# A change to a kernel

A Trainium2 kernel in raw Bass. Each change is traced through the code before it is run; then its result is given, and at the end why.

## The inputs

From the reference program:

~~~python
kernel_name = 'mk_flamingo_gated_d1_seqx_r8_361fb1'
~~~

The reference program's inputs, by name, type and shape:

~~~text
x: float32 [8, 128, 512]
ctx_4096: float32 [8, 128, 512]
mask_BxSxS2_bk0: bool [8, 128, 128]
g_xattn: float32 [1]
g_ffn: float32 [1]
L0_xattn_position_bias: float32 [32, 128, 128]
L0_xattn_ln_weight: float32 [512]
L0_xattn_w_q: float32 [4096, 512]
L0_xattn_w_k: float32 [4096, 512]
L0_xattn_w_v: float32 [4096, 512]
L0_xattn_w_out: float32 [512, 4096]
L0_ffn_W_base: float32 [512, 512]
L0_ffn_b_base: float32 [512]
L0_ffn_W_router: float32 [8, 512]
L0_ffn_A: float32 [8, 16, 512]
L0_ffn_B: float32 [8, 512, 16]
~~~

## The kernel

This version passes the check below. Parts that the changes do not touch are left out, as marked.

~~~python
from contextlib import ExitStack
import concourse.bass as bass
from concourse import mybir
F32 = mybir.dt.float32
F32R = mybir.dt.float32r
BF16 = mybir.dt.bfloat16
U8 = mybir.dt.uint8
U32 = mybir.dt.uint32
ALU = mybir.AluOpType
ACT = mybir.ActivationFunctionType
AX = mybir.AxisListType
P = 128
B = 8
D = 512
DC = D // P
H = 32
HALF = B // 2
W = HALF * P
PAIRS = H // 2
STEPS = 4 * PAIRS
E = 8
R = 16
ER = E * R
LW = ER + E
EPS = 1e-5
SCALING = 32 / R
MASKED = 1e30
WARM_UP = 30
M1, M2, M3, M4, M5, M6, M7 = range(7)
VORD = (M1, M2, M5, M6, M7, M3, M4)
UORD = (M1, M2, M6, M5, M7, M3, M4)
NP = 7
GROUPS = 4
HT = ((0, 0), (1, 1), (0, 1), (1, 0))
STEP_OF = {ht: j for j, ht in enumerate(HT)}
SLOT_PRODUCTS = ((2, 2), (1, 2), (2, 2), (1, 2))
WRING = 4
VRING = 5
ORING = 4
EARLY = 5
EARLY_PAIRS = 3
LAST_PAIRS = 4
ROUTE_SHIFTED = 3
ROUTE_STEPS = 19
X_SPLITS = {(2, 1): (0,), (2, 2): (1,), (2, 3): (2,), (2, 4): (3,), (2, 5): (4,), (2, 6): (5,), (3, 0): (6,)}
def flamingo_block(nc, x, ctx_t, mask, gates, bias, ln_w, w_qk, w_v, w_o, w_base, w_lora, w_up, b_base, out):
    v_dram = nc.dram_tensor("v_spill", (PAIRS, 2, 2, P, HALF, P), F32, kind="Internal").ap()
    at_dram = nc.dram_tensor("at_spill", (PAIRS, P, 2, 2, W), F32, kind="Internal").ap()
    stack = ExitStack()
    with stack:
        def sb(name, shape, dt=F32, on=stack):
            return on.enter_context(nc.sbuf_tensor(name, shape, dt))
        def sem(name):
            return stack.enter_context(nc.semaphore(name))
        mask8 = sb("mask8", [P, B, P], U8)
        mneg = sb("mneg", [P, B, P], BF16)
        ident = sb("ident", [P, P])
        allowed = sb("allowed", [P, B])
        lnw = sb("lnw", [P, DC])
        gate = sb("gate", [P, 2])
        tg = sb("tg", [P, 2])
        half_pow = sb("half_pow", [P, 2, HALF])
        stats = sb("stats", [P, B, 6])
        mv = sb("mv", [P, B, 2])
        scales = sb("scales", [P, 2, B])
        shift = sb("shift", [P, B])
        gated = sb("gated", [P, 2, B])
        nmax = sb("nmax", [P, HALF])
        sums = sb("sums", [P, HALF])
        rinv = sb("rinv", [P, HALF])
        expert = sb("expert", [P, E])
        first = ExitStack()
        with first:
            sb("x_pad0", [P, 9 * 2048], on=first)
            xs1 = sb("xs1", [P, HALF, D], on=first)
            sb("x_pad2", [P, 2048], on=first)
            x_raw = [sb("x_raw0", [P, HALF, D], on=first)]
            sb("x_pad1", [P, 2048], on=first)
            x_raw.append(sb("x_raw1", [P, HALF, D], on=first))
            tok = sb("tok", [P, 2 * DC * W], on=first)
            xs = sb("xs", [P, HALF, D], on=first)
            raw_v = sb("raw_v", [P, 2, 2, 2, W], on=first)
            wv = sb("wv", [P, 2, 2, 2, W], F32R, on=first)
            sv = sb("sv", [P, 2, 2, W], on=first)
            v_tmp = sb("v_tmp", [P, 2, HALF, W], on=first)
            stage = sb("stage", [P, HALF, HALF, P], on=first)
        second = ExitStack()
        cb, xb = {}, {}
# ... lines 89 to 106 left out
        with third:
# ... lines 108 to 113 left out
            sb("o_pad", [P, 1024], on=third)
            acc = sb("acc", [P, B, D], on=third)
            raw_base = sb("raw_base", [P, DC, D], on=third)
            base_hi = sb("base_hi", [P, DC, D], F32R, on=third)
# ... lines 118 to 121 left out
            raw_up = sb("raw_up", [P, D], on=third)
            up_hi = sb("up_hi", [P, D], F32R, on=third)
            up_lo = sb("up_lo", [P, D], F32R, on=third)
            bb = sb("bb", [P, D], on=third)
            xn = sb("xn", [P, 2, D], on=third)
            x1_hi = sb("x1_hi", [P, HALF, DC, P], F32R, on=third)
            x1_lo = sb("x1_lo", [P, HALF, DC, P], F32R, on=third)
            hw = sb("hw", [P, 2, P], on=third)
            hwt = sb("hwt", [P, 2, 2, P], F32R, on=third)
            lg = sb("lg", [P, 2, E], on=third)
            lmax = sb("lmax", [P, 2], on=third)
# ... lines 133 to 140 left out
        bank = [stack.enter_context(nc.psum_tensor(f"bank{n}", [P, W], F32)) for n in range(8)]
# ... lines 142 to 145 left out
        ps_o = [bank[6], bank[7], bank[0], bank[4], bank[5], bank[1], bank[2], bank[3]]
        ps_x1 = [ps_o[0], ps_o[1], ps_o[3], ps_o[4], ps_o[0], ps_o[1], ps_o[6], ps_o[7]]
        ps_lora = [ps_o[2], ps_o[5], ps_o[2], ps_o[5]]
        b11_in, a11_in, early_hi_ok, early_lo_ok = sem("b11_in"), sem("a11_in"), sem("early_hi_ok"), sem("early_lo_ok")
# ... lines 150 to 171 left out
        acc_ok, x1_ok, bn1_ok, mv1_ok, rstd1_ok, x1n_ok, x1b_ok = [
            sem(n) for n in ("acc_ok", "x1_ok", "bn1_ok", "mv1_ok", "rstd1_ok", "x1n_ok", "x1b_ok")]
# ... lines 174 to 176 left out
        hwt_ps, hwt_hi_ok, hwt_lo_ok, y_ps, y_ok = [sem(n) for n in ("hwt_ps", "hwt_hi_ok", "hwt_lo_ok", "y_ps", "y_ok")]
        stored = sem("stored")
# ... lines 179 to 181 left out
        def ctx_q(c, n):
            return ctx_raw[:, n, 2 * c:2 * c + 2, :]
        def x_q(c, n):
            return x_f[:, 2 * c:2 * c + 2, W * n:W * n + W]
        def token_source(quarter, m):
            return {M1: quarter(0, 0), M2: quarter(1, 0), M3: quarter(1, 1), M4: tt[1], M5: tt[0], M6: tt[1], M7: tt[0]}[m]
        def x_of(t):
            return x_raw[t // HALF][:, t % HALF, :]
        def by_chunk(weights):
            return weights.rearrange("p k (c n) -> p c k n", c=2)
        def by_pair(weights):
            return weights.rearrange("p c (k n) -> p c k n", k=2)
        def first_wv(c):
            return raw_v[:, 0, 0, :, 2 * P * c:2 * P * c + 2 * P]
        def first_split(n, c):
            return wv[:, 0, n, c, :].rearrange("p (k n) -> p k n", k=2)
        def raw_v_q(r, c):
            return raw_v[:, r, c, :, :]
        def wv_source(m):
            return {M1: raw_v_q(0, 0), M2: raw_v_q(0, 1), M3: sv[:, 1, :, :], M4: raw_v_q(1, 1),
                    M5: sv[:, 0, :, :], M6: sv[:, 1, :, :], M7: sv[:, 0, :, :]}[m]
        def raw_q(p, r, c):
            return raw[:, p % 2, r, :, c, :]
        def wq_source(p, m):
            return {M1: raw_q(p, 0, 0), M2: raw_q(p, 0, 1), M3: sq[:, 1, :, :], M4: raw_q(p, 1, 1),
                    M5: sq[:, 0, :, :], M6: sq[:, 1, :, :], M7: sq[:, 2, :, :]}[m]
        def cols(k):
            return slice(P * k, P * k + P)
        def v_evac(g, m, t):
            at = {M1: 0, M5: 1, M6: 2, M4: 3, M2: 0, M7: 1, M3: 2}[m]
            return (16 if m in (M1, M5, M6, M4) else 12) * g + 4 * at + t + 1
        def evac(p, m, w):
            at = {M1: 0, M6: 1, M5: 2, M4: 3, M2: 0, M7: 1, M3: 2}[m]
            return (8 if m in (M1, M5, M6, M4) else 6) * p + 2 * at + w + 1
        def unit_of(p, m):
            return NP * p + UORD.index(m)
        def three_passes(pe, dst, pairs, first=True, last=True):
            n, total = 0, 3 * len(pairs)
            for (l_hi, l_lo), (r_hi, r_lo) in pairs:
                for a, b in ((l_hi, r_hi), (l_hi, r_lo), (l_lo, r_hi)):
                    mm = pe.matmul(dst, a, b, start=first and n == 0, stop=last and n == total - 1, skip_group_check=True)
                    n += 1
            return mm
        STAGE_ORDER = (M2, M7, M3, M4)
        def stage_use(g, m):
            return 4 * g + STAGE_ORDER.index(m)
        def slot_products(s):
            if s < STEPS - 4:
                return SLOT_PRODUCTS[s % 4][0] + 1, SLOT_PRODUCTS[s % 4][1]
            return (1, 1) if s == STEPS - 4 else (0, 1)
        QUARTER = {M2: (0, 0), M7: (1, 1), M3: (0, 1), M4: (1, 0)}
        QSTEP = {m: STEP_OF[QUARTER[m]] for m in QUARTER}
        block = stack.enter_context(nc.Block())
        @block.sync
        def _(sp):
            def load_wv(g, r, c):
                own = w_v[4 * g + 2 * r:4 * g + 2 * r + 2, :, W * c:W * c + W]
                sp.dma_start(raw_v[:, r, c, :, :], own.rearrange("k p n -> p k n")).then_inc(wv_in[r][c], 16)
            def load_ctx(c, n):
                sp.dma_start(ctx_q(c, n), ctx_t[n, :, 2 * c:2 * c + 2, :]).then_inc(ctx_in[c, n], 16)
# ... lines 242 to 255 left out
            def store_v(g, m):
                r, n = QUARTER[m]
                for t in range(HALF):
                    if m == M4:
                        sp.wait_ge(va_ok, v_evac(g, m, t))
                    else:
                        sp.wait_ge(vd_ok, v_evac(g, m, t))
                    first_pair = 4 * g + 2 * r
                    dst = v_dram[first_pair:first_pair + 2, :, n, :, t, :].rearrange("q h p d -> p (q h) d")
                    sp.dma_start(dst, stage[:, t, :, :]).then_inc(v_stored[t], 16)
            def load_wq(p):
                for r in range(2):
                    sp.dma_start(raw[:, p % 2, r, :, :, :].rearrange("p w c n -> p (w c n)"),
                                 w_qk[2 * p + r, :, :]).then_inc(wq_in[p % 2][r], 16)
            def load_bias(p):
                sp.dma_start(bias_sb[:, p % 2, :, :], bias[p, :, :, :]).then_inc(bias_in[p % 2], 16)
            def load_v(s):
                h, n = HT[s % 4]
                sp.dma_start(v_sb[:, s % VRING, :, :], v_dram[s // 4, h, n, :, :, :]).then_inc(v_in[s % VRING], 16)
            for g in range(GROUPS):
                more = g + 1 < GROUPS
                store_v(g, M2)
                if more:
# ... lines 279 to 281 left out
                    load_wv(g + 1, 1, 0)
                else:
                    sp.wait_ge(xb_lo_ok, NP)
                    load_wq(0)
# ... lines 286 to 302 left out
            def load_o(q):
                for h in range(2):
                    if q:
                        sp.wait_ge(o_lo_ok, 4 * (q - 1) + 2 * h + 2)
                    sp.dma_start(raw_at[:, h, :], at_dram[q, :, h, :, :].rearrange("p t n -> p (t n)")).then_inc(o_in[h], 16)
                    sp.dma_start(raw_wo[:, h, :], w_o[q, :, D * h:D * h + D]).then_inc(o_in[h], 16)
            for p in range(PAIRS):
                if p + 2 < PAIRS:
                    sp.wait_ge(wq_lo_ok, NP * (p + 1))
                    load_wq(p + 2)
                for j in range(4):
                    s = 4 * p + j
                    h, n = HT[j]
                    sp.wait_ge(at_ok, s + 1)
                    sp.dma_start(at_dram[p, :, h, n, :], at_sb[:, s % 2, :]).then_inc(at_stored[s % 2], 16)
                    if s + VRING < STEPS:
                        sp.wait_ge(a_ps, s + 1)
                        load_v(s + VRING)
                    if j == 2 and p + 2 < PAIRS:
                        sp.wait_ge(bm_ok, 4 * p + 4)
                        load_bias(p + 2)
                    if (p, j) == (PAIRS - 2, 0):
                        sp.wait_ge(prod, 2 * (NP * (PAIRS - 1) + 1))
                        load_o(0)
                    if (p, j) == (PAIRS - 2, 1):
                        load_o(1)
                    if (p, j) == (PAIRS - 2, 3):
                        load_o(2)
                    if (p, j) == (PAIRS - 1, 1):
                        load_o(3)
            for n in range(2):
                sp.wait_ge(at_stored[n], 16 * STEPS // 2)
            load_o(4)
            sp.dma_start(acc[:, :, :], x).then_inc(x2_in, 16)
            load_o(5)
            sp.dma_start(raw_base[:, :, :].rearrange("p c n -> p (c n)"), w_base).then_inc(base_in, 16)
            load_o(6)
            sp.dma_start(raw_lora[:, :, :].rearrange("p c n -> p (c n)"), w_lora).then_inc(lora_in, 16)
            sp.dma_start(raw_up[:, :], w_up).then_inc(up_in, 16)
            sp.dma_start(bb[:, :], b_base).then_inc(bb_in, 16)
            for q in range(7, PAIRS):
                load_o(q)
            for t in range(B):
                sp.wait_ge(y_ok, t + 1)
                sp.dma_start(out[:, t, :], acc[:, t, :]).then_inc(stored, 16)
            sp.wait_ge(stored, 16 * B)
        @block.gpsimd
        def _(pool):
            pool.memset(ident[:, :], 0.0).then_inc(ident_zero, 1)
            pool.wait_ge(ident_zero, 1)
            pool.affine_select(out=ident[:, :], in_=ident[:, :], compare_op=ALU.not_equal, fill=1.0,
                               base=0, pattern=[[-1, P]], channel_multiplier=1).then_inc(ident_ok, 1)
            for e in range(E):
                pool.memset(expert[:, e:e + 1], float(e)).then_inc(consts_ok, 1)
            pool.memset(half_pow[:, :, :], -0.5).then_inc(consts_ok, 1)
            steps = [0]
            def link(op):
                op.then_inc(pool_chain, 1)
                steps[0] += 1
                pool.wait_ge(pool_chain, steps[0])
            def token_sum(n, quarter, ok, lo_ok):
                if n == 1:
                    pool.tensor_tensor(tt[0], quarter(0, 1), quarter(0, 0), ALU.subtract).then_inc(ok, 1)
                if n == 2:
                    pool.wait_ge(ok, 1)
                    pool.tensor_tensor(tt[1], quarter(1, 1), tt[0], ALU.subtract).then_inc(ok, 1)
                if n == 3:
                    pool.wait_ge(ok, 2)
                    pool.wait_ge(lo_ok, VORD.index(M5) + 1)
                    pool.tensor_tensor(tt[0], quarter(1, 1), quarter(0, 1), ALU.subtract).then_inc(ok, 1)
                if n == 4:
                    pool.wait_ge(lo_ok, VORD.index(M6) + 1)
                    pool.tensor_tensor(tt[1], quarter(1, 0), tt[1], ALU.subtract).then_inc(ok, 1)
            def rms_scales(h):
                own = slice(HALF * h, HALF * h + HALF)
                pool.wait_ge(mv_ok, HALF * h + HALF)
                mean, var = mv[:, own, 0], mv[:, own, 1]
                link(pool.tensor_scalar(scales[:, 0, own], var, EPS, 0.0, ALU.add, ALU.add))
                link(pool.tensor_scalar(scales[:, 1, own], scales[:, 0, own], EPS, 0.0, ALU.mult, ALU.add))
                link(pool.tensor_tensor(scales[:, 1, own], scales[:, 1, own], var, ALU.add))
                link(pool.tensor_tensor(scales[:, :, own], scales[:, :, own], half_pow[:, :, :], ALU.pow))
                link(pool.tensor_tensor(shift[:, own], mean, scales[:, 1, own], ALU.mult))
                pool.tensor_scalar(shift[:, own], shift[:, own], -1.0, 0.0, ALU.mult, ALU.add).then_inc(scales_ok, 1)
            pool.wait_ge(ctx_in[1, 1], 16)
            token_sum(2, ctx_q, ct_ok, cb_lo_ok)
# ... lines 388 to 393 left out
            pool.wait_ge(mask_in, 16)
            pool.tensor_scalar(mneg[:, :, :], mask8[:, :, :], -1.0, MASKED, ALU.add, ALU.mult).then_inc(mneg_ok, 1)
            pool.wait_ge(tanh_ok, 1)
            link(pool.tensor_scalar(gated[:, 0, :], scales[:, 0, :], tg[:, 0:1], -1.0, ALU.mult, ALU.mult))
            link(pool.tensor_tensor(gated[:, 1, :], mv[:, :, 0], gated[:, 0, :], ALU.mult))
            pool.tensor_scalar(gated[:, 0, :], gated[:, 0, :], -1.0, 1.0, ALU.mult, ALU.add).then_inc(gs_ok, 1)
            pool.wait_ge(xf_ok, 2 * DC)
            pool.wait_ge(xr_used, B)
# ... lines 402 to 405 left out
            def mask_step(s):
                p, j = s // 4, s % 4
                h, n = HT[j]
                if j == 0:
                    pool.wait_ge(bias_in[p % 2], 16 * (p // 2) + 16)
                if s:
                    pool.wait_ge(scored, s)
                else:
                    pool.wait_ge(mneg_ok, 1)
                head_bias = bias_sb[:, p % 2, h:h + 1, :].to_broadcast([P, HALF, P])
                pool.tensor_tensor(bm[:, :, :], head_bias, mneg[:, HALF * n:HALF * n + HALF, :], ALU.add).then_inc(bm_ok, 1)
            pool.wait_ge(wv_lo_ok, NP * GROUPS)
            mask_step(0)
# ... lines 419 to 424 left out
            def rstd1(g):
                own = slice(2 * g, 2 * g + 2)
                pool.wait_ge(mv1_ok, 2 * g + 2)
                link(pool.tensor_scalar(scales[:, 0, own], mv[:, own, 1], EPS, 0.0, ALU.add, ALU.add))
                pool.tensor_tensor(scales[:, 0, own], scales[:, 0, own], half_pow[:, 0, 0:2], ALU.pow).then_inc(rstd1_ok, 1)
            def add_bias(g):
                for t in (2 * g, 2 * g + 1):
                    pool.wait_ge(x1n_ok, t + 1)
                    pool.tensor_tensor(acc[:, t, :], acc[:, t, :], bb[:, :], ALU.add).then_inc(x1b_ok, 1)
            pool.wait_ge(bg_ok, 1)
            for g in range(4):
# ... lines 436 to 438 left out
        def _(act):
            def token_hi(i, quarter, into, sums_ok, hi_ok, loaded=None):
                m = VORD[i]
                if m in (M1, M2, M3):
                    if loaded:
                        act.wait_ge(loaded[{M1: (0, 0), M2: (1, 0), M3: (1, 1)}[m]], 16)
                else:
                    act.wait_ge(sums_ok, {M5: 1, M6: 2, M7: 3, M4: 4}[m])
                act.activation(into[m][:, 0, :, :], token_source(quarter, m), ACT.Copy).then_inc(hi_ok, 1)
            def wv_hi(v):
                g, i = divmod(v, NP)
                m = VORD[i]
                if m in (M1, M2, M4):
                    r, c = {M1: (0, 0), M2: (0, 1), M4: (1, 1)}[m]
                    act.wait_ge(wv_in[r][c], 16 * g + 16)
                else:
                    act.wait_ge(sv_ok, 4 * g + {M5: 1, M6: 2, M7: 3, M3: 4}[m])
                if v >= 2:
                    act.wait_ge(v_prod, HALF * (v - 1))
                act.activation(by_pair(wv[:, v % 2, 0, :, :]), by_chunk(wv_source(m)), ACT.Copy).then_inc(wv_hi_ok, 1)
# ... lines 459 to 478 left out
            def scale_tokens(h):
                act.wait_ge(scales_ok, h + 1)
                for n in range(HALF):
                    t = HALF * h + n
                    act.activation((xs, xs1)[h][:, n, :], x_raw[h][:, n, :], ACT.Identity, bias=shift[:, t:t + 1],
                                   scale=scales[:, 1, t:t + 1]).then_inc(xr_ok, 1)
            def transposed_tokens(h):
                act.wait_ge(xr_used, HALF * h + HALF)
                if h == 0:
                    act.wait_ge(ct_ok, 4)
                for c in range(DC):
                    act.activation(x_f[:, c, W * h:W * h + W], ps_vd[c][:, :], ACT.Copy, scale=lnw[:, c:c + 1]).then_inc(xf_ok, 1)
            def wq_hi(u):
                p, i = divmod(u, NP)
                m = UORD[i]
                if m in (M1, M2, M4):
                    act.wait_ge(wq_in[p % 2][1 if m == M4 else 0], 16 * (p // 2) + 16)
                else:
                    act.wait_ge(sq_ok, 4 * p + {M5: 1, M6: 2, M7: 3, M3: 4}[m])
# ... lines 498 to 510 left out
            for v in range(NP * GROUPS):
# ... lines 512 to 527 left out
                if (g, i) == (0, NP - 1):
                    act.wait_ge(small_in, 32)
                    act.activation(tg[:, :], gate[:, :], ACT.Tanh).then_inc(tanh_ok, 1)
                if (g, i) == (1, 2):
                    act.wait_ge(cb_lo_ok, NP)
# ... lines 533 to 560 left out
            def softmax_exp(s):
                act.wait_ge(nmax_ok, s + 1)
                for k in range(HALF):
                    last = act.activation(pr[:, s % 2, cols(k)], pr[:, s % 2, cols(k)], ACT.Exp, bias=nmax[:, k:k + 1],
                                          accum_out=sums[:, k:k + 1])
                last.then_inc(exp_ok, 1)
            def o_hi(q):
                for h in range(2):
# ... lines 569 to 573 left out
                    elif q < ORING:
                        act.wait_ge(prod, 2 * NP * PAIRS)
                    else:
                        act.wait_ge(o_pair, q - ORING + 1)
                    act.activation(at_hl[q % ORING][:, 0, h, :], raw_at[:, h, :], ACT.Copy).then_inc(o_hi_ok, 1)
# ... lines 579 to 581 left out
            def copy_attention(s):
                if s >= 0:
                    act.wait_ge(a_ps, s + 1)
                    if s >= 2:
                        act.wait_ge(at_stored[s % 2], 16 * (s // 2))
                    act.activation(at_sb[:, s % 2, :], ps_at[:, :], ACT.Copy).then_inc(at_ok, 1)
# ... lines 588 to 618 left out
            for q in range(ORING, PAIRS):
                o_hi(q)
                if q == 4:
                    act.wait_ge(x2_in, 16)
                    for t in range(B):
                        act.activation(acc[:, t, :], acc[:, t, :], ACT.Identity, bias=gated[:, 1, t:t + 1],
                                       scale=gated[:, 0, t:t + 1]).then_inc(acc_ok, 1)
                if q == 5:
                    act.wait_ge(base_in, 16)
                    act.activation(base_hi[:, :, :], raw_base[:, :, :], ACT.Copy).then_inc(ffn_hi_ok, 1)
                if q == 6:
                    act.wait_ge(lora_in, 16)
                    act.activation(lora_hi[:, :, :], raw_lora[:, :, :], ACT.Copy).then_inc(ffn_hi_ok, 1)
                    act.wait_ge(up_in, 16)
                    act.activation(up_hi[:, :], raw_up[:, :], ACT.Copy).then_inc(ffn_hi_ok, 1)
            def tokens1_hi(g):
                for t in (2 * g, 2 * g + 1):
                    act.wait_ge(x1t_ps, t + 1)
                    act.activation(x1_hi[:, t % HALF, :, :], ps_x1[t][:, :], ACT.Copy).then_inc(x1t_hi_ok, 1)
            def router_exp(g):
                act.wait_ge(route, ROUTE_STEPS * g + ROUTE_SHIFTED)
                act.activation(lg[:, :, :], lg[:, :, :], ACT.Exp).then_inc(lexp_ok, 1)
            def hwt_hi(g):
                act.wait_ge(hwt_ps, g + 1)
                if g:
                    act.wait_ge(y_ps, 2 * g)
                act.activation(hwt[:, :, 0, :], ps_lora[g][:, 0:2 * P], ACT.Copy).then_inc(hwt_hi_ok, 1)
            tokens1_hi(0)
            router_exp(0)
            tokens1_hi(1)
            hwt_hi(0)
            router_exp(1)
            tokens1_hi(2)
            hwt_hi(1)
            router_exp(2)
            tokens1_hi(3)
            hwt_hi(2)
            router_exp(3)
            hwt_hi(3)
        @block.vector
        def _(ve):
            def lo(dst, src, hi):
                return ve.tensor_tensor(dst, src, hi.bitcast(F32), ALU.subtract)
            def moments(batches, source, bn_sem, mv_sem):
                for t in batches:
                    ve.bn_stats(stats[:, t, :], source(t)).then_inc(bn_sem, 1)
                for t in batches:
                    ve.wait_ge(bn_sem, t + 1)
                    ve.bn_aggr(mv[:, t, :], stats[:, t, :]).then_inc(mv_sem, 1)
            def token_lo(i, quarter, into, hi_ok, lo_ok):
                m = VORD[i]
                ve.wait_ge(hi_ok, i + 1)
                lo(into[m][:, 1, :, :], token_source(quarter, m), into[m][:, 0, :, :]).then_inc(lo_ok, 1)
            def first_sums():
                ve.wait_ge(ctx_in[0, 1], 16)
                ve.tensor_tensor(tt[0], ctx_q(0, 1), ctx_q(0, 0), ALU.subtract).then_inc(ct_ok, 1)
                wv_sum(0, 1)
                wv_sum(0, 2)
            def wv_sum(g, n):
                if n == 1:
                    ve.wait_ge(wv_in[1][0], 16 * g + 16)
                    ve.wait_ge(wv_in[1][1], 16 * g + 16)
                    if g:
                        ve.wait_ge(wv_lo_ok, NP * (g - 1) + VORD.index(M7) + 1)
                    ve.tensor_tensor(sv[:, 0, :, :], raw_v_q(1, 0), raw_v_q(1, 1), ALU.add).then_inc(sv_ok, 1)
                if n == 2:
                    ve.wait_ge(wv_in[0][0], 16 * g + 16)
                    ve.wait_ge(sv_ok, 4 * g + 1)
                    if g:
                        ve.wait_ge(wv_lo_ok, NP * (g - 1) + VORD.index(M3) + 1)
                    ve.tensor_tensor(sv[:, 1, :, :], sv[:, 0, :, :], raw_v_q(0, 0), ALU.subtract).then_inc(sv_ok, 1)
                if n == 3:
                    ve.wait_ge(sv_ok, 4 * g + 2)
                    ve.wait_ge(wv_lo_ok, NP * g + VORD.index(M5) + 1)
                    ve.tensor_tensor(sv[:, 0, :, :], raw_v_q(0, 0), raw_v_q(1, 0), ALU.subtract).then_inc(sv_ok, 1)
                if n == 4:
                    ve.wait_ge(wv_in[0][1], 16 * g + 16)
                    ve.wait_ge(sv_ok, 4 * g + 2)
                    ve.wait_ge(wv_lo_ok, NP * g + VORD.index(M6) + 1)
                    ve.tensor_tensor(sv[:, 1, :, :], raw_v_q(0, 1), sv[:, 1, :, :], ALU.subtract).then_inc(sv_ok, 1)
            def wv_lo(v):
                ve.wait_ge(wv_hi_ok, v + 1)
                lo(by_pair(wv[:, v % 2, 1, :, :]), by_chunk(wv_source(VORD[v % NP])), by_pair(wv[:, v % 2, 0, :, :])).then_inc(wv_lo_ok, 1)
            def v_sums(v):
                g, i = divmod(v, NP)
                m = VORD[i]
                if m not in (M2, M7, M3):
                    return
                for t in range(HALF):
                    ve.wait_ge(v_prod, HALF * v + t + 1)
                    if stage_use(g, m):
                        ve.wait_ge(v_stored[t], 16 * stage_use(g, m))
                    dst = stage[:, t, :, :].rearrange("p h d -> p (h d)")
                    if m == M2:
                        ve.wait_ge(va_ok, v_evac(g, M1, t))
                        ve.tensor_tensor(dst, ps_vd[t][:, :], v_tmp[:, 0, t, :], ALU.add).then_inc(vd_ok, 1)
                    if m == M7:
                        ve.wait_ge(va_ok, v_evac(g, M5, t))
                        ve.tensor_tensor(dst, ps_va[t][:, :], v_tmp[:, 0, t, :], ALU.add).then_inc(vd_ok, 1)
                    if m == M3:
                        ve.wait_ge(va_ok, v_evac(g, M6, t))
                        ve.tensor_tensor(dst, ps_vd[t][:, :], v_tmp[:, 1, t, :], ALU.add).then_inc(vd_ok, 1)
            for c, hi_b, hi_a, n, lo_b, lo_a in ((0, early_hi_ok, early_hi_ok, 1, early_lo_ok, early_lo_ok),
                                                 (1, cb_hi_ok, wv_hi_ok, 0, cb_lo_ok, wv_lo_ok)):
                ve.wait_ge(hi_b, 1)
                lo(cb[M1][:, 1, c, :], ctx_raw[:, 0, c, :], cb[M1][:, 0, c, :]).then_inc(lo_b, 1)
                ve.wait_ge(hi_a, 1 + n)
                lo(first_split(1, c), first_wv(c), first_split(0, c)).then_inc(lo_a, 1)
            for v in range(NP * GROUPS):
                g, i = divmod(v, NP)
                if g == 0 and i + 1 < NP:
                    token_lo(i + 1, ctx_q, cb, cb_hi_ok, cb_lo_ok)
                if v + 1 < NP * GROUPS:
                    wv_lo(v + 1)
                if v == 0:
                    first_sums()
                if g and i < 2:
                    wv_sum(g, i + 1)
                v_sums(v)
                if i in (1, 2):
                    wv_sum(g, i + 2)
                if (g, i) == (0, NP - 1):
                    ve.wait_ge(x_in[0], 16)
                    moments(range(0, HALF), x_of, bn_ok, mv_ok)
                if (g, i) == (1, 1):
                    ve.wait_ge(x_in[1], 16)
                    moments(range(HALF, B), x_of, bn_ok, mv_ok)
                if (g, i) == (1, 0):
                    ve.wait_ge(mask_in, 16)
                    ve.tensor_reduce(allowed[:, :], mask8[:, :, :], AX.X, ALU.max).then_inc(allowed_ok, 1)
                for n in X_SPLITS.get((g, i), ()):
                    token_lo(n, x_q, xb, xb_hi_ok, xb_lo_ok)
            ve.wait_ge(allowed_ok, 1)
            def wq_sum(p, n):
                if n == 1:
                    ve.wait_ge(wq_in[p % 2][1], 16 * (p // 2) + 16)
                    if p:
                        ve.wait_ge(wq_lo_ok, unit_of(p - 1, M5) + 1)
                    ve.tensor_tensor(sq[:, 0, :, :], raw_q(p, 1, 0), raw_q(p, 1, 1), ALU.add).then_inc(sq_ok, 1)
                if n == 2:
                    ve.wait_ge(wq_in[p % 2][0], 16 * (p // 2) + 16)
                    ve.wait_ge(sq_ok, 4 * p + 1)
                    if p:
                        ve.wait_ge(wq_lo_ok, unit_of(p - 1, M3) + 1)
                    ve.tensor_tensor(sq[:, 1, :, :], sq[:, 0, :, :], raw_q(p, 0, 0), ALU.subtract).then_inc(sq_ok, 1)
                if n == 3:
                    if p:
                        ve.wait_ge(wq_lo_ok, unit_of(p - 1, M7) + 1)
                    ve.tensor_tensor(sq[:, 2, :, :], raw_q(p, 0, 0), raw_q(p, 1, 0), ALU.subtract).then_inc(sq_ok, 1)
                if n == 4:
# ... lines 769 to 771 left out
            def wq_lo(u):
                p, i = divmod(u, NP)
                ve.wait_ge(wq_hi_ok, u + 1)
                lo(wq[:, u % WRING, 1, :, :], wq_source(p, UORD[i]), wq[:, u % WRING, 0, :, :]).then_inc(wq_lo_ok, 1)
            def product_done(n):
# ... lines 777 to 784 left out
                if m == M2:
                    ve.wait_ge(ea_ok, evac(p, M1, w))
                    ve.tensor_tensor(dst[:, QSTEP[M2], :], ps_e[w][:, :], tmp[:, 0, w, :], ALU.add).then_inc(ed_ok, 1)
                if m == M7:
                    ve.wait_ge(ea_ok, evac(p, M5, w))
                    ve.tensor_tensor(dst[:, QSTEP[M7], :], ps_a[(2 * p + w) % 3][:, :], tmp[:, 0, w, :], ALU.add).then_inc(ed_ok, 1)
                if m == M3:
                    ve.wait_ge(ea_ok, evac(p, M6, w))
                    ve.tensor_tensor(dst[:, QSTEP[M3], :], ps_e[w][:, :], tmp[:, 1, w, :], ALU.add).then_inc(ed_ok, 1)
                if w == 1 and u + WRING < NP * PAIRS:
                    wq_lo(u + WRING)
            def scores(s):
                ve.wait_ge(s_ps, s + 1)
                ve.wait_ge(bm_ok, s + 1)
                if s >= 2:
                    ve.wait_ge(t_ps, s - 1)
                ve.tensor_tensor(pr[:, s % 2, :], ps_s[:, :], bm[:, :, :].rearrange("p b n -> p (b n)"), ALU.add).then_inc(scored, 1)
                ve.wait_ge(scored, s + 1)
                ve.tensor_reduce(nmax[:, :], pr[:, s % 2, :].rearrange("p (b k) -> p b k", b=HALF), AX.X, ALU.max,
                                 negate=True).then_inc(nmax_ok, 1)
            def probabilities(s):
                n = HT[s % 4][1]
                ve.wait_ge(exp_ok, s + 1)
                ve.reciprocal(rinv[:, :], sums[:, :]).then_inc(inv_ok, 1)
                ve.wait_ge(inv_ok, 2 * s + 1)
                ve.tensor_tensor(rinv[:, :], rinv[:, :], allowed[:, HALF * n:HALF * n + HALF], ALU.mult).then_inc(inv_ok, 1)
                ve.wait_ge(inv_ok, 2 * s + 2)
                own = pr[:, s % 2, :].rearrange("p (b k) -> p b k", b=HALF)
                ve.tensor_tensor(own, own, rinv[:, :].unsqueeze(2).to_broadcast([P, HALF, P]), ALU.mult).then_inc(pr_ok, 1)
            def o_lo(q):
                for h in range(2):
                    ve.wait_ge(o_hi_ok, 4 * q + 2 * h + 2)
                    lo(at_hl[q % ORING][:, 1, h, :], raw_at[:, h, :], at_hl[q % ORING][:, 0, h, :]).then_inc(o_lo_ok, 1)
                    lo(wo_hl[q % ORING][:, 1, h, :], raw_wo[:, h, :], wo_hl[q % ORING][:, 0, h, :]).then_inc(o_lo_ok, 1)
# ... lines 819 to 835 left out
            for p in range(PAIRS):
                for j in range(4):
                    s = 4 * p + j
                    before, after = slot_products(s)
                    if s + 1 < STEPS:
                        scores(s + 1)
                    if j == 0 and p + 1 < PAIRS:
                        wq_sum(p + 1, 4)
                    for n in range(done, done + before + after - 1):
                        product_done(n)
                    if j in (1, 2, 3) and p + 2 < PAIRS:
                        wq_sum(p + 2, j)
                    done += before + after - 1
# ... lines 849 to 858 left out
            for q in range(ORING, PAIRS):
# ... lines 860 to 863 left out
                if q == 6:
                    ve.wait_ge(ffn_hi_ok, 2)
                    lo(lora_lo[:, :, :], raw_lora[:, :, :], lora_hi[:, :, :]).then_inc(ffn_lo_ok, 1)
                    ve.wait_ge(ffn_hi_ok, 3)
                    lo(up_lo[:, :], raw_up[:, :], up_hi[:, :]).then_inc(ffn_lo_ok, 1)
                    ve.wait_ge(bb_in, 16)
                    ve.tensor_scalar(bb[:, :], bb[:, :], tg[:, 1:2], None, ALU.mult).then_inc(bg_ok, 1)
            def add_output(t):
                ve.wait_ge(o_ps, t + 1)
                ve.wait_ge(acc_ok, t + 1)
                ve.scalar_tensor_tensor(acc[:, t, :], ps_o[t][:, :], tg[:, 0:1], acc[:, t, :], ALU.mult, ALU.add).then_inc(x1_ok, 1)
                ve.wait_ge(x1_ok, t + 1)
                moments((t,), lambda t: acc[:, t, :], bn1_ok, mv1_ok)
            def center(g):
                ve.wait_ge(rstd1_ok, g + 1)
                for t in (2 * g, 2 * g + 1):
                    if t >= 2:
                        ve.wait_ge(x1t_ps, t - 1)
                    ve.tensor_scalar(xn[:, t % 2, :], acc[:, t, :], mv[:, t, 0:1], scales[:, 0, t:t + 1],
                                     ALU.subtract, ALU.mult).then_inc(x1n_ok, 1)
            def tokens1_lo(g):
                for t in (2 * g, 2 * g + 1):
                    ve.wait_ge(x1t_hi_ok, t + 1)
                    lo(x1_lo[:, t % HALF, :, :], ps_x1[t][:, :].rearrange("p (c n) -> p c n", c=DC),
                       x1_hi[:, t % HALF, :, :]).then_inc(x1t_lo_ok, 1)
            steps = [0]
            def link(op, wait=True):
                op.then_inc(route, 1)
                steps[0] += 1
                if wait:
                    ve.wait_ge(route, steps[0])
            def spread(ap, n):
                return ap.unsqueeze(2).to_broadcast([P, 2, n])
            def routing(g):
                ve.wait_ge(lora_ps, g + 1)
                lora = ps_lora[g][:, 0:2 * LW].rearrange("p (b n) -> p b n", b=2)
                link(ve.tensor_copy(lg[:, :, :], lora[:, :, ER:LW]))
                link(ve.tensor_reduce(lmax[:, :], lg[:, :, :], AX.X, ALU.max))
                link(ve.tensor_tensor(lg[:, :, :], lg[:, :, :], spread(lmax[:, :], E), ALU.subtract))
                assert steps[0] == ROUTE_STEPS * g + ROUTE_SHIFTED
                ve.wait_ge(lexp_ok, g + 1)
                link(ve.tensor_reduce(lsum[:, :], lg[:, :, :], AX.X, ALU.add))
                link(ve.reciprocal(linv[:, :], lsum[:, :]))
                link(ve.tensor_tensor(lg[:, :, :], lg[:, :, :], spread(linv[:, :], E), ALU.mult))
                for k in range(2):
                    link(ve.max(top[:, k, :], lg[:, k, :]), wait=k == 1)
                for k in range(2):
                    link(ve.max_index(top_i[:, k, :], top[:, k, :], lg[:, k, :]), wait=k == 1)
                link(ve.tensor_copy(top_f[:, :, :], top_i[:, :, 0:2]), wait=False)
                link(ve.tensor_tensor(lsum[:, :], top[:, :, 0], top[:, :, 1], ALU.add))
                link(ve.reciprocal(linv[:, :], lsum[:, :]))
                link(ve.scalar_tensor_tensor(tw[:, :, :], top[:, :, 0:2], SCALING, spread(linv[:, :], 2), ALU.mult, ALU.mult))
                numbers = expert[:, :].unsqueeze(1).to_broadcast([P, 2, E])
                for n in range(2):
                    link(ve.tensor_tensor(hot[:, n, :, :], numbers, spread(top_f[:, :, n], E), ALU.is_equal), wait=n == 1)
                for n in range(2):
                    link(ve.tensor_tensor(hot[:, n, :, :], hot[:, n, :, :], spread(tw[:, :, n], E), ALU.mult), wait=n == 1)
                link(ve.tensor_tensor(comb[:, :, :], hot[:, 0, :, :], hot[:, 1, :, :], ALU.add))
                assert steps[0] == ROUTE_STEPS * (g + 1)
                if g:
                    ve.wait_ge(hwt_ps, g)
                weight = comb[:, :, :].unsqueeze(3).to_broadcast([P, 2, E, R])
                ve.tensor_tensor(hw[:, :, :].rearrange("p b (e r) -> p b e r", e=E),
                                 lora[:, :, 0:ER].rearrange("p b (e r) -> p b e r", e=E), weight, ALU.mult).then_inc(hw_ok, 1)
            def hwt_lo(g):
                ve.wait_ge(hwt_hi_ok, g + 1)
                lo(hwt[:, :, 1, :], ps_lora[g][:, 0:2 * P].rearrange("p (b n) -> p b n", b=2), hwt[:, :, 0, :]).then_inc(hwt_lo_ok, 1)
            def finish(g):
                for t in (2 * g, 2 * g + 1):
                    ve.wait_ge(y_ps, t + 1)
                    ve.wait_ge(x1b_ok, t + 1)
                    ve.scalar_tensor_tensor(acc[:, t, :], ps_x1[t][:, :], tg[:, 1:2], acc[:, t, :], ALU.mult, ALU.add).then_inc(y_ok, 1)
            ve.wait_ge(consts_ok, E + 1)
            add_output(0)
            add_output(1)
            center(0)
            add_output(2)
            tokens1_lo(0)
            add_output(3)
            center(1)
            add_output(4)
            routing(0)
            tokens1_lo(1)
            add_output(5)
            hwt_lo(0)
            center(2)
            finish(0)
            add_output(6)
            routing(1)
            tokens1_lo(2)
            add_output(7)
            hwt_lo(1)
            center(3)
            finish(1)
            routing(2)
            tokens1_lo(3)
            hwt_lo(2)
            routing(3)
            finish(2)
            hwt_lo(3)
            finish(3)
        @block.tensor
        def _(pe):
            pe.wait_ge(ident_ok, 1)
            for _ in range(WARM_UP):
                pe.transpose(ps_vd[3][:, 0:P], ident[:, :], ident[:, :])
            def first_product():
                for c, b_ok, a_ok, n in ((0, early_lo_ok, early_lo_ok, 2), (1, cb_lo_ok, wv_lo_ok, 1)):
                    pe.wait_ge(b_ok, n)
                    pe.wait_ge(a_ok, n)
                    for t in range(HALF):
                        mm = three_passes(pe, ps_va[t][:, :], [((cb[M1][:, 0, c, cols(t)], cb[M1][:, 1, c, cols(t)]),
                                                                (wv[:, 0, 0, c, :], wv[:, 0, 1, c, :]))],
                                          first=c == 0, last=c == 1)
                        if c == 1:
                            mm.then_inc(v_prod, 1)
            def v_product(v, tokens=range(HALF)):
# ... lines 981 to 985 left out
                for t in tokens:
                    if m == M1 and g:
                        pe.wait_ge(va_ok, v_evac(g - 1, M4, t))
                    if m == M2 and g:
                        pe.wait_ge(vd_ok, v_evac(g - 1, M3, t))
                        if g == 2:
# ... lines 992 to 1000 left out
                    if m == M4:
                        pe.wait_ge(vd_ok, v_evac(g, M7, t))
                    dst = (ps_vd if m in (M2, M5, M3) else ps_va)[t]
                    three_passes(pe, dst[:, :], [((cb[m][:, 0, c, cols(t)], cb[m][:, 1, c, cols(t)]),
                                                  (wv[:, v % 2, 0, c, :], wv[:, v % 2, 1, c, :])) for c in range(2)],
                                 first=m in (M1, M2, M5)).then_inc(v_prod, 1)
            def token_transposes(h):
                if h == 0:
                    pe.wait_ge(vd_ok, v_evac(1, M3, HALF - 1))
                for n in range(HALF):
                    pe.wait_ge(xr_ok, HALF * h + n + 1)
                    for c in range(DC):
                        if h and n == 0:
                            pe.wait_ge(xf_ok, c + 1)
                        last = pe.transpose(ps_vd[c][:, cols(n)], (xs, xs1)[h][:, n, cols(c)], ident[:, :])
                    last.then_inc(xr_used, 1)
            first_product()
            for v in range(1, NP * GROUPS):
                if v == 2 * NP - 1:
# ... lines 1020 to 1022 left out
                    token_transposes(1)
                else:
                    v_product(v)
            def product(n):
# ... lines 1027 to 1032 left out
                if m == M1:
                    pe.wait_ge(xb_lo_ok, NP)
                    before = 2 * p + w - 3
                    if before >= 0:
                        pe.wait_ge(ea_ok, evac(before // 2, M4, before % 2))
                    else:
                        pe.wait_ge(vd_ok, 12 * GROUPS)
                if m == M2:
                    if p:
                        pe.wait_ge(ed_ok, evac(p - 1, M3, w))
                    else:
                        pe.wait_ge(va_ok, 16 * GROUPS)
                if m == M6:
# ... lines 1046 to 1056 left out
                three_passes(pe, dst[:, :], [((wq[:, slot, 0, w, cols(c)], wq[:, slot, 1, w, cols(c)]),
                                              (tokens[:, 0, c, :], tokens[:, 1, c, :])) for c in range(2)],
                             first=m in (M1, M2, M5)).then_inc(prod, 1)
            def scores(s):
                p, j = s // 4, s % 4
                if j == QSTEP[M4]:
                    pe.wait_ge(ea_ok, evac(p, M4, 1))
                else:
                    pe.wait_ge(ed_ok, 6 * p + 2 * j + 2)
                if s:
                    pe.wait_ge(scored, s)
                for k in range(HALF):
                    last = pe.matmul(ps_s[:, cols(k)], q_sb[:, j, cols(k)], k_sb[:, j, cols(k)], start=True, stop=True)
                last.then_inc(s_ps, 1)
            def transposes(s):
                if s:
                    pe.wait_ge(pt_ok, s)
                pe.wait_ge(pr_ok, s + 1)
                for k in range(HALF):
                    last = pe.transpose(ps_t[:, cols(k)], pr[:, s % 2, cols(k)], ident[:, :])
                last.then_inc(t_ps, 1)
            def attention(s):
                pe.wait_ge(pt_ok, s + 1)
                pe.wait_ge(v_in[s % VRING], 16 * (s // VRING) + 16)
                if s:
                    pe.wait_ge(at_ok, s)
                for k in range(HALF):
                    last = pe.matmul(ps_at[:, cols(k)], v_sb[:, s % VRING, k, :], pt_sb[:, cols(k)], start=True, stop=True)
                last.then_inc(a_ps, 1)
            def output(q, b):
                if q == 0:
                    if b == 0:
                        pe.wait_ge(ea_ok, evac(PAIRS - 2, M4, 1))
                    elif b in (1, 2):
                        pe.wait_ge(ed_ok, evac(PAIRS - 1, M3, b - 1))
                    elif b in (3, 4):
                        pe.wait_ge(ea_ok, evac(PAIRS - 1, M4, b - 3))
                    elif b == 5:
                        pe.wait_ge(scored, STEPS)
                    elif b == 6:
                        pe.wait_ge(pt_ok, STEPS)
                    else:
                        pe.wait_ge(at_ok, STEPS)
                pe.wait_ge(o_lo_ok, 4 * q + 4)
                at, wo = at_hl[q % ORING], wo_hl[q % ORING]
                return three_passes(pe, ps_o[b][:, :], [((at[:, 0, h, cols(b)], at[:, 1, h, cols(b)]),
                                                         (wo[:, 0, h, :], wo[:, 1, h, :])) for h in range(2)],
                                    first=q == 0, last=q == PAIRS - 1)
            for n in range(2 * NP):
                if n == 10:
# ... lines 1107 to 1110 left out
            for p in range(PAIRS):
                for j in range(4):
# ... lines 1113 to 1116 left out
                    if p + 1 < PAIRS:
                        for n in range(done, done + before):
                            product(n)
                    else:
                        for _ in range(2):
                            output(*early.pop(0))
                    transposes(s)
                    if p + 1 < PAIRS:
                        for n in range(done + before, done + before + after):
                            product(n)
                        done += before + after
                    else:
                        for _ in range(min(2, len(early))):
                            output(*early.pop(0))
                    attention(s)
            for q in range(PAIRS - LAST_PAIRS):
                for b in range(EARLY if q < EARLY_PAIRS else 0, B):
                    mm = output(q, b)
                mm.then_inc(o_pair, 1)
            def last_outputs(b, pairs=LAST_PAIRS):
                for q in range(PAIRS - pairs, PAIRS):
                    mm = output(q, b)
                mm.then_inc(o_ps, 1)
            def x1_transposes(t):
                pe.wait_ge(x1n_ok, t + 1)
                if t in (2, 3):
                    pe.wait_ge(x1_ok, t + 2)
                if t in (4, 5):
                    pe.wait_ge(y_ok, t - 3)
                if t in (6, 7):
                    pe.wait_ge(x1_ok, t + 1)
                for c in range(DC):
                    last = pe.transpose(ps_x1[t][:, cols(c)], xn[:, t % 2, cols(c)], ident[:, :])
                last.then_inc(x1t_ps, 1)
            def tokens1(t):
                return [(x1_hi[:, t % HALF, c, :], x1_lo[:, t % HALF, c, :]) for c in range(DC)]
            def lora(g):
                pe.wait_ge(ffn_lo_ok, 3)
                pe.wait_ge(x1_ok, 3 if g == 0 else 6)
                for t in (2 * g, 2 * g + 1):
                    pe.wait_ge(x1t_lo_ok, t + 1)
                    mm = three_passes(pe, ps_lora[g][:, LW * (t % 2):LW * (t % 2) + LW],
                                      [(tok1, (lora_hi[:, c, :], lora_lo[:, c, :])) for c, tok1 in enumerate(tokens1(t))])
                mm.then_inc(lora_ps, 1)
            def base(t, chunks=range(DC)):
                pe.wait_ge(x1t_lo_ok, t + 1)
                three_passes(pe, ps_x1[t][:, :], [(tokens1(t)[c], (base_hi[:, c, :], base_lo[:, c, :])) for c in chunks],
                             first=0 in chunks, last=False)
            def hw_transposes(g):
                pe.wait_ge(hw_ok, g + 1)
                for k in range(2):
                    last = pe.transpose(ps_lora[g][:, cols(k)], hw[:, k, :], ident[:, :])
                last.then_inc(hwt_ps, 1)
            def up(g):
                pe.wait_ge(hwt_lo_ok, g + 1)
                for t in (2 * g, 2 * g + 1):
                    three_passes(pe, ps_x1[t][:, :], [((hwt[:, t % 2, 0, :], hwt[:, t % 2, 1, :]), (up_hi[:, :], up_lo[:, :]))],
                                 first=False).then_inc(y_ps, 1)
            for b in (0, 1):
                for q in range(PAIRS - LAST_PAIRS, PAIRS - 1):
                    output(q, b)
            for b in (0, 1):
                output(PAIRS - 1, b).then_inc(o_ps, 1)
            last_outputs(2)
            x1_transposes(0)
            x1_transposes(1)
            last_outputs(3)
            lora(0)
            last_outputs(4)
            base(0)
            base(1)
            x1_transposes(2)
            x1_transposes(3)
            last_outputs(5)
            hw_transposes(0)
            lora(1)
            up(0)
            last_outputs(6)
            base(2)
            base(3)
            x1_transposes(4)
            x1_transposes(5)
            last_outputs(7)
            hw_transposes(1)
            lora(2)
            up(1)
            base(4)
            x1_transposes(6)
            x1_transposes(7)
            base(5)
            hw_transposes(2)
# ... lines 1208 to 1219 left out
    def chunks(w, n):
        w = a(w)
        return w.reshape(-1, n, DC, P).transpose(0, 3, 2, 1).reshape(-1, P, DC * n)
# ... lines 1223 to 1238 left out
def kernel(**inputs):
    import numpy as np
    import concourse.bacc as bacc
    from concourse.bass_utils import run_bass_kernel_spmd
    nc = bacc.Bacc("TRN2", target_bir_lowering=False, num_devices=1)
    arrays, args = {}, {}
    for name, array in _layouts(**inputs).items():
        array = np.ascontiguousarray(array)
        arrays[f"in_{name}"] = array
        args[name] = nc.dram_tensor(f"in_{name}", array.shape, mybir.dt.from_np(array.dtype), kind="ExternalInput").ap()
    args["out"] = nc.dram_tensor("out_y", (P, B, D), F32, kind="ExternalOutput").ap()
# ... lines 1250 to 1253 left out
~~~

## The check

Each version is built for the chip and then run in the instruction-level simulator with its race detector on. The run must end, and the outputs must be finite and agree with the reference within bounds. A version can fail by a data race, a semaphore race, a deadlock, NaN or inf, wrong values, a read of memory that it has not written, or a refusal by the build. The simulator fills memory that was never written with NaN and refuses most reads of bytes that still belong to an earlier tile.

## Change 1, to the kernel above

~~~diff
--- before.py
+++ after.py
@@ -40,6 +40,7 @@
 EARLY = 5
 EARLY_PAIRS = 3
 LAST_PAIRS = 4
+LAST_HALVES = (slice(0, D // 2), slice(D // 2, D))
 ROUTE_SHIFTED = 3
 ROUTE_STEPS = 19
 X_SPLITS = {(2, 1): (0,), (2, 2): (1,), (2, 3): (2,), (2, 4): (3,), (2, 5): (4,), (2, 6): (5,), (3, 0): (6,)}
@@ -342,10 +343,13 @@
             sp.dma_start(bb[:, :], b_base).then_inc(bb_in, 16)
             for q in range(7, PAIRS):
                 load_o(q)
-            for t in range(B):
+            for t in range(B - 1):
                 sp.wait_ge(y_ok, t + 1)
                 sp.dma_start(out[:, t, :], acc[:, t, :]).then_inc(stored, 16)
-            sp.wait_ge(stored, 16 * B)
+            for n, own in enumerate(LAST_HALVES):
+                sp.wait_ge(y_ok, B + n)
+                sp.dma_start(out[:, B - 1, own], acc[:, B - 1, own]).then_inc(stored, 16)
+            sp.wait_ge(stored, 16 * (B + 1))
         @block.gpsimd
         def _(pool):
             pool.memset(ident[:, :], 0.0).then_inc(ident_zero, 1)
@@ -673,7 +677,6 @@
                 ve.wait_ge(ctx_in[0, 1], 16)
                 ve.tensor_tensor(tt[0], ctx_q(0, 1), ctx_q(0, 0), ALU.subtract).then_inc(ct_ok, 1)
                 wv_sum(0, 1)
-                wv_sum(0, 2)
             def wv_sum(g, n):
                 if n == 1:
                     ve.wait_ge(wv_in[1][0], 16 * g + 16)
@@ -732,7 +735,7 @@
                     wv_lo(v + 1)
                 if v == 0:
                     first_sums()
-                if g and i < 2:
+                if i < 2 and v:
                     wv_sum(g, i + 1)
                 v_sums(v)
                 if i in (1, 2):
@@ -930,9 +933,11 @@
                 lo(hwt[:, :, 1, :], ps_lora[g][:, 0:2 * P].rearrange("p (b n) -> p b n", b=2), hwt[:, :, 0, :]).then_inc(hwt_lo_ok, 1)
             def finish(g):
                 for t in (2 * g, 2 * g + 1):
+                    ve.wait_ge(x1b_ok, t + 1)
                     ve.wait_ge(y_ps, t + 1)
-                    ve.wait_ge(x1b_ok, t + 1)
-                    ve.scalar_tensor_tensor(acc[:, t, :], ps_x1[t][:, :], tg[:, 1:2], acc[:, t, :], ALU.mult, ALU.add).then_inc(y_ok, 1)
+                    for own in LAST_HALVES if t == B - 1 else (slice(0, D),):
+                        ve.scalar_tensor_tensor(acc[:, t, own], ps_x1[t][:, own], tg[:, 1:2], acc[:, t, own],
+                                                ALU.mult, ALU.add).then_inc(y_ok, 1)
             ve.wait_ge(consts_ok, E + 1)
             add_output(0)
             add_output(1)
~~~

### Trace

1. The hunks, in order.
- Hunk 1 adds `LAST_HALVES = (slice(0, 256), slice(256, 512))`.
- Hunk 2 (Sync): the store loop runs t = 0..6; row 7 of `acc` goes out as two DMAs behind `y_ok` waits at `B + n`; the final `stored` wait becomes `16 * (B + 1)`.
- Hunk 3 (Vector): `wv_sum(0, 2)` leaves `first_sums`. It touches `sv[:, 1]`, `sv_ok`, `wv_in[0][0]`.
- Hunk 4 (Vector): the condition `g and i < 2` becomes `i < 2 and v`, which adds the call `wv_sum(0, 2)` at v = 1.
- Hunk 5 (Vector, `finish`): the waits on `x1b_ok` and `y_ps` swap; for t = 7 the `scalar_tensor_tensor` is split in two, on `ps_x1[7]` (`ps_o[7]`, bank 3) and `acc[:, 7]`, each incrementing `y_ok`.

2. Hunk 4, run by hand. v = 0: `v` is 0, no call, and `first_sums` supplies `wv_sum(0, 1)`. v = 1 (g = 0, i = 1): new call `wv_sum(0, 2)`. v = 7: `wv_sum(1, 1)`; v = 8: `wv_sum(1, 2)`; v = 21, 22: `wv_sum(3, 1)`, `wv_sum(3, 2)`. For g ≥ 1 nothing differs. Each group still increments `sv_ok` four times in the order n = 1, 2, 3, 4, so the totals hold. Only the position of `wv_sum(0, 2)` in the Vector stream moves.

3. The Vector stream for g = 0 after the change.
- v = 0: `token_lo(1)`, `wv_lo(1)`, ctx subtract (`ct_ok` 1), `wv_sum(0, 1)` (`sv_ok` 1); `v_sums(0)` returns for M1.
- v = 1: `token_lo(2)`, `wv_lo(2)`, `wv_sum(0, 2)` (`sv_ok` 2), `v_sums(1)` for M2, `wv_sum(0, 3)` (`sv_ok` 3).
- v = 2: `token_lo(3)`, `wv_lo(3)`, `wv_sum(0, 4)` (`sv_ok` 4).

4. Does something now ahead of `wv_sum(0, 2)` need `sv_ok` ≥ 2? The newly preceding items are `token_lo(2)` and `wv_lo(2)`. `wv_lo(2)` has `ve.wait_ge(wv_hi_ok, v + 1)`, value 3, met by `wv_hi(2)`. VORD[2] is M5, so `wv_hi(2)` waits `sv_ok` ≥ 4·0 + 1 = 1, given at v = 0, and `v_prod` ≥ HALF·(2 − 1) = 4. The four increments come from `first_product`, which waits on `early_lo_ok` 2, `cb_lo_ok` 1 and `wv_lo_ok` 1, all produced before the loop. `token_lo(2)` waits `cb_hi_ok` ≥ 3; `token_hi(2)` for M5 waits `ct_ok` ≥ 1, given at v = 0. The first consumer of value 2 on Scalar is `wv_hi(3)` (M6, `4 * g + 2`), whose Vector counterpart `wv_lo(3)` is at v = 2, after the moved call. On the printed lines no cycle forms.

5. The remaining exposure is the Scalar issue order: a cycle would need `wv_hi(3)` issued before `token_hi(2)` or `wv_hi(2)`. The Scalar loop over v (lines 512 to 527, with `v_copies`) is left out. The printed code constrains it. `wv_hi(3)` waits `v_prod` ≥ 8, that is product v = 1, which reads `cb[M2]` and `wv[:, 1]`, both finished at v = 0. The `wv_hi_ok` counting in `wv_lo` requires `wv_hi(2)` before `wv_hi(3)`. For g ≥ 1 the Vector stream already places `wv_lo(7g + 2)` ahead of `wv_sum(g, 2)`, so that pairing is compatible with the loop. The position of `token_hi(2)` relative to `wv_hi(3)` is the one unseen item.

6. Read after write into the moved instruction. It computes `sv[:, 1] = sv[:, 0] - raw_v_q(0, 0)`. It carries its own waits: `wv_in[0][0]` ≥ 16 and `sv_ok` ≥ 1. The Trainium skill, VectorE: DVE Perf Modes, warns that a same-engine read after write needs a semaphore; `ve.wait_ge(sv_ok, 4 * g + 1)` is that semaphore. No wait was lost with the removed line, since the waits live inside `wv_sum`.

7. Write after read around it. Could `sv[:, 0]` be overwritten while the moved instruction reads it? The next writer is n = 3, which has `ve.wait_ge(sv_ok, 4 * g + 2)`, so it starts after completion. Concurrent accesses by `wv_hi(2)` and `wv_lo(2)` to `sv[:, 0]` are reads. `sv[:, 1]` has no earlier access in g = 0; its readers are `wv_hi(3)` (waits value 2), `wv_lo(3)` (waits `wv_hi_ok` 4, behind `wv_hi(3)`) and n = 4 (waits value 2).

8. Can the reload of `raw_v[:, 0, 0]` for g = 1 overtake the later read? The wait before that `load_wv` is in left-out lines (279 to 281, 286 to 302). `raw_v_q(0, 0)` is also read by n = 3, which comes after n = 2 and waits for its completion. Any correct guard must cover n = 3, and so covers n = 2 in its new place, which is the same place it holds for g = 1, 2, 3.

9. Is `sv_ok` still unambiguous? n = 2 waits for value 1 and n = 3 for value 2, all on one engine, so each value has one producer.

10. `finish`, counts of `y_ok`. t = 0..6 give values 1..7. For t = 7 the half 0:256 gives 8 and the half 256:512 gives 9. Sync waits `t + 1` = 1..7, then `B + 0` = 8 before storing `acc[:, 7, 0:256]` and 9 before `acc[:, 7, 256:512]`. The Trainium skill, PSUM — Partial Sum Buffer, states that the Vector queue is strict FIFO and that an increment attached to an engine instruction fires on its completion; value 8 therefore belongs to the first half. The Tensor waits `y_ok` ≥ 1, 2 in `x1_transposes(4, 5)` are unaffected.

11. The first half's DMA reads columns 0:256 while Vector writes 256:512: 1 KiB ranges per partition that do not overlap. The two Vector halves also touch disjoint bytes, so no wait is needed between them. Both follow `x1b_ok` ≥ 8 (bias add on `acc[:, 7]` done) and `y_ps` ≥ 8 (last `up` matmul into bank 3 complete). Swapping two waits that both precede the instruction changes nothing. Each half has one PSUM tensor input, [128, 256] fp32, and writes SBUF, which is legal. No other engine touches bank 3 after `y_ps` 8 on the printed lines: `tokens1_hi(3)` read it before `x1t_lo_ok` released `base(7)`.

12. `stored`: 7 + 2 = 9 DMAs at 16 each give 144 = `16 * (B + 1)`. The only wait is for the full total, so shared counting cannot pass early. The two DRAM destinations `out[:, 7, own]` are disjoint and together cover row 7, with 128 partitions and contiguous 1 KiB runs.

13. Weighing. No fault was found that is certain or visible on the printed lines. The riskiest new access is the store of `acc[:, 7, 0:256]` beside the second Vector half, closed by `sp.wait_ge(y_ok, B + n)` and disjoint columns. The moved `wv_sum(0, 2)` is closed by its own `sv_ok` waits, with a small residue in the unseen Scalar order. The forecast is a pass.

Verdict before the run: it passes the check (chance of passing: 90 in 100).

### Result

The version passed the check.

## Why change 1 passed

A near version failed with a data race:

~~~text
PsumBankConflict: PSUM bank conflict (core 0): DVE READ(bank3) and the earlier PE WRITE(bank3) both use PSUM bank 3, partitions 0-31, and nothing orders them: the earlier instruction is PE instruction #3873 and engine DVE is only synchronized with PE instructions through #3870.
Prior Instruction I-10166 :  PE Matmult out=[dt.float32@bank3_set+256:[[512, 128], [1, 256]]] in=[dt.float32r@up_hi_set+256:[[512, 128], [1, 256]], dt.float32r@hwt_set+384:[[512, 128], [1, 128]]] start_tensor_calc=False stop_tensor_calc=True tile_size=(128, 128) tile_position=(0, 0)  update:S[y_ps]++1
[cut]
~~~

From that version to this one:

~~~diff
--- before.py
+++ after.py
@@ -935,6 +935,6 @@
                 for t in (2 * g, 2 * g + 1):
                     ve.wait_ge(x1b_ok, t + 1)
-                    for n, own in enumerate(LAST_HALVES if t == B - 1 else (slice(0, D),)):
-                        ve.wait_ge(y_ps, t + n + 1)
+                    ve.wait_ge(y_ps, t + 1)
+                    for own in LAST_HALVES if t == B - 1 else (slice(0, D),):
                         ve.scalar_tensor_tensor(acc[:, t, own], ps_x1[t][:, own], tg[:, 1:2], acc[:, t, own],
                                                 ALU.mult, ALU.add).then_inc(y_ok, 1)
@@ -1176,7 +1176,6 @@
                 pe.wait_ge(hwt_lo_ok, g + 1)
                 for t in (2 * g, 2 * g + 1):
-                    for own in LAST_HALVES if t == B - 1 else (slice(0, D),):
-                        three_passes(pe, ps_x1[t][:, own], [((hwt[:, t % 2, 0, :], hwt[:, t % 2, 1, :]),
-                                                             (up_hi[:, own], up_lo[:, own]))], first=False).then_inc(y_ps, 1)
+                    three_passes(pe, ps_x1[t][:, :], [((hwt[:, t % 2, 0, :], hwt[:, t % 2, 1, :]), (up_hi[:, :], up_lo[:, :]))],
+                                 first=False).then_inc(y_ps, 1)
             for b in (0, 1):
                 for q in range(PAIRS - LAST_PAIRS, PAIRS - 1):
~~~

The tightest place is the split of row 7 in `finish`: two Vector reads of `ps_x1[7]`, which is `ps_o[7]`, `bank[3]`. The rule comes from the Trainium skill, PSUM — Partial Sum Buffer: two engines must be kept apart by bank and quadrant, even on disjoint columns. Here `up` writes `ps_x1[t][:, :]` whole, the last of its three matmuls increments `y_ps`, and `ve.wait_ge(y_ps, t + 1)` at value 8 precedes both halves. No Tensor write to bank 3 is then in flight.

The near version also split `up`: three matmuls on columns 0:256 gave `y_ps` 8, three on 256:512 gave 9. Its first Vector half waited `t + n + 1` = 8, so it could read bank 3 while the second three ran. The message matches: the prior matmul writes `bank3_set+256`, 256 columns, as #3873, and DVE is synchronized only through #3870, three matmuls earlier. The reader's own line is cut from the message, but the second half waits for `y_ps` 9, which #3873 itself gives, so the unordered reader is the first half. By that page such a collision raises an error and mostly gives the reader wrong data on a chip (not run).

The stores hold because `sp.wait_ge(y_ok, B + n)` waits for 8 and 9 over disjoint columns, and `stored` ends at 9 × 16 = 144. The moved `wv_sum(0, 2)` keeps its own `ve.wait_ge(sv_ok, 4 * g + 1)`.

The trace in hindsight. Step 11 decided it: both halves follow `y_ps` ≥ 8, the last `up` matmul into bank 3. Step 13 ranked the half store as riskiest; the near run points to the bank 3 read instead. Steps 5 and 8 rested on left-out lines (the Scalar order, the wait before `load_wv`). Step 4 took `token_hi(2)` waiting on `ct_ok` from an unprinted call, and step 11 leaned on the unprinted end of the Tensor stream for `base(7)` and `up(3)`. The run ended with no deadlock and no race reported, which settles these doubts in the simulator; the chip was not run.

To carry over. When the evacuation of a PSUM tile is split into column halves, check that the wait before the first half covers the last matmul into that bank, since disjoint columns of one bank and quadrant still collide. The SBUF-to-DRAM stores can be split by bytes, each behind its own semaphore value, with the final total recounted.
